# A change to a kernel

A Trainium2 kernel in raw Bass. Each change is traced through the code before it is run; then its result is given, and at the end why.

## The inputs

The reference program's inputs, by name, type and shape:

~~~text
x: float32 [12500, 256]
src: int32 [200000]
dst: int32 [200000]
edge_weight1: float32 [200000, 1]
L0_gnn_Wq: float32 [256, 256]
L0_gnn_Wk: float32 [256, 256]
L0_gnn_Wv: float32 [256, 256]
L0_gnn_Wp: float32 [256, 256]
L0_gnn_bp: float32 [256]
L0_gnn_ln1_g: float32 [256]
L0_gnn_ln1_b: float32 [256]
L0_gnn_ln2_g: float32 [256]
L0_gnn_ln2_b: float32 [256]
L0_gnn_W1: float32 [256, 1024]
L0_gnn_b1: float32 [1024]
L0_gnn_W2: float32 [1024, 256]
L0_gnn_b2: float32 [256]
L1_gnn_W_lin: float32 [256, 256]
L1_gnn_b_lin: float32 [256]
L1_gnn_W_gat: float32 [256, 256]
L1_gnn_attn_l: float32 [8, 32]
L1_gnn_attn_r: float32 [8, 32]
L1_gnn_gat_bias: float32 [256]
~~~

## The kernel

This version passes the check below. Parts that the changes do not touch are left out, as marked.

~~~python
from contextlib import ExitStack
import concourse.bass as bass
from concourse import mybir
F32 = mybir.dt.float32
I32 = mybir.dt.int32
ALU = mybir.AluOpType
ACT = mybir.ActivationFunctionType
AXX = mybir.AxisListType.X
P = 128
N, D, H, E = 12500, 256, 8, 200000
HD = D // H
FFN = 4 * D
# ... lines 13 to 15 left out
SPAN = 2 * P
NSPAN = -(-E // SPAN)
ST = 8
CH = 2 * ST
RW = CH + 1
# ... lines 21 to 26 left out
BIG = 1.0e30
# ... lines 28 to 31 left out
class Chain:
    def __init__(self, eng, sem, per):
        self.eng, self.sem, self.per, self.k, self.n = eng, sem, per, 0, 0
    def start(self, n):
        self.k, self.n = 0, n
    def did(self, ins):
        ins.then_inc(self.sem, 1)
        self.k += 1
    def sync(self):
        self.eng.wait_ge(self.sem, self.n * self.per + self.k)
    def seq(self, ins):
        self.did(ins)
        self.sync()
    def end(self):
        assert self.k == self.per, (self.k, self.per)
class Blk:
    def __init__(self, n, layer):
        self.n, self.layer, self.c = n, layer, n + layer * NB
        self.par, self.quad, self.half = n % 2, n % 4, n // 2
        self.slot, self.glap = n % RING[layer], n // RING[layer]
        self.live = 0 <= n < NB
# ... lines 53 to 75 left out
def wait(eng, sem, count):
    if isinstance(count, int) and count <= 0:
        return
    eng.wait_ge(sem, count)
def build(nc, x, last, edges, Wq, Wk, Wv, Wp, bp, g1, b1n, g2, b2n, W1, b1, W2, b2,
          Wl, bl, Wg, al, ar, gb, out):
    ctx = ExitStack()
    with ctx:
        def sb(name, shape, dt=F32):
            return ctx.enter_context(nc.sbuf_tensor(name, shape, dt))
        def sem(name):
            return ctx.enter_context(nc.semaphore(name))
        def dram(name, shape):
            return nc.dram_tensor(name, shape, F32, kind="Internal").ap()
        kv_tab = dram("kv_tab", (NPAD, KVW))
        q_tab = dram("q_tab", (NPAD, D))
        h_tab = dram("h_tab", (NPAD, D))
        ft_tab = dram("ft_tab", (NPAD, FTW))
# ... lines 94 to 101 stand in the diff
        tile_of = sb("tile_of", [P, NS])
        same = sb("same", [P, NS])
        tile_row = sb("tile_row", [1, NS], I32)
        endstep = sb("endstep", [1, NT], I32)
        endf = sb("endf", [1, NT])
        last_i = sb("last_i", [P, LC], I32)
        last_t = sb("last_t", [P, LC], I32)
        last_f = sb("last_f", [P, LC])
        last_s = sb("last_s", [P, LC])
        mhalf = sb("mhalf", [P, 1])
        GW = max(RING[0] * CH * KVW, RING[1] * CH * FTW)
        Gf = sb("Gf", [P, GW])[:, :]
        rows = [[Gf[:, k * CH * w:(k + 1) * CH * w].rearrange("p (c w) -> p c w", c=CH) for k in range(n)]
                for n, w in ((RING[0], KVW), (RING[1], FTW))]
        ef = sb("ef", [P, NB, CH, 4], I32)
        qs = sb("qs", [P, ST, D])
        oh = sb("oh", [P, 4, CH, P])
        oht = sb("oht", [P, 2, 4, P])
        oh0 = sb("oh0", [P, 2, 2])
        prod = sb("prod", [P, 2, 2, D])
        absd = sb("absd", [P, 2, 4, P])
        ev = sb("ev", [P, 4, 2, HV])
        acc = sb("acc", [P, 2, ST, HV])
        accr = sb("accr", [P, HV])
# ... lines 126 to 146 stand in the diff
        used = [0]
        def carve(n):
            a = used[0]
            used[0] += n
            assert used[0] <= GW
            return Gf[:, a:a + n]
        st = sb("st", [P, 4, 6])
        mv = sb("mv", [P, 4, 2])
# ... lines 155 to 175 left out
        dloc, lk = [ef[:, :, :, k].bitcast(F32) for k in (1, 2)]
        ohf = oh[:, :, :, :].rearrange("p a c n -> p (a c n)")
        accf = acc[:, :, :, :].rearrange("p a s n -> p (a s n)")
        cmp_ = [(ohf if c < 4 else accf)[:, (c % 4) * NS:(c % 4 + 1) * NS] for c in range(LC)]
        cmpe = [ev[:, :, :, :].rearrange("p a k n -> p (a k n)")[:, c * NT:(c + 1) * NT] for c in range(LC)]
        S_ = {}
        for name in """const_made gather_free stats_made setup_loaded path_dve path_pe w_loaded
            q_x0 q_x1 q_x2 q_x3 q_dve q_rstd q_relu q_tr q_hT q_mm q_ka q_st0 q_st1 q_st2 q_st3 q_vq
            m_w m_wge m_acc m_h m_x m_dve0 m_dve1 m_dve2 m_dve3 m_var1 m_var2 m_var3 m_rs1 m_rs2 m_rs3
            m_tr0 m_tr1 m_tr2 m_tr3 m_cp0 m_cp1 m_cp2 m_cp3 m_mm0 m_mm1 m_mm2 m_mm3 m_w1 m_gelu
            m_sxh m_sft m_rdacc m_fo m_xb m_hb m_h1b f_in0 f_in1 f_in2 f_in3 f_dve f_st0 f_st1""".split():
# ... lines 187 to 201 stand in the diff
        block = ctx.enter_context(nc.Block())
        def hc(ap):
            return ap.rearrange("p (h c) -> p h c", h=H)
        def hv(ap):
            return ap.rearrange("p (h w) -> p h w", h=H)
        @block.sync
        def _(sp):
            sp.dma_start(last_i[:, :], last.rearrange("(p c) -> p c", c=LC)).then_inc(S_["setup_loaded"], 16)
            for w, src in ((w_v, Wv), (w_kq[:, :, 0:D], Wk), (w_kq[:, :, D:2 * D], Wq)):
                sp.dma_start(w, src.rearrange("(k p) n -> p k n", p=P)).then_inc(S_["w_loaded"], 16)
            def q_load(t, k):
                wait(sp, S_["q_dve"], QN * (t - 3))
# ... lines 214 to 240 left out
            def q_rows(layer, B, s, t):
                tab, w = (q_tab, D) if layer == 0 else (er_tab, H)
                wait(sp, E_["qexp"], (B.c - 1) * ST + s + 1)
# ... lines 244 to 250 left out
            def edge_phase(layer):
# ... lines 252 to 254 left out
                for b in range(NB):
                    B, ahead = Blk(b, layer), Blk(b + 2, layer)
                    for s in range(ST):
                        q_rows(layer, B, s, tile(B, s))
                        if layer == 0 and ahead.live:
                            edge_rows(ahead, s, tile(ahead, s))
                for par in range(2):
                    sp.wait_ge(acs[layer][par], 16 * ST * (NB // 2))
# ... lines 263 to 271 left out
            def m_turn(t):
                if not isinstance(t, int) or t < NT:
                    wait(sp, S_["m_rdacc"], t)
                    e = sp.value_load(endstep[0:1, bass.ds(t, 1)], min_val=0, max_val=NS - 1)
                    sp.dma_start(at_in, sums[bass.ds(e * P, P), :]).then_inc(S_["m_acc"], 16)
                    wait(sp, S_["m_hb"], t)
                    sp.dma_start(ht, h_tab[bass.ds(t * P, P), :]).then_inc(S_["m_h"], 16)
                if not isinstance(t, int) or 2 <= t <= NT + 1:
                    wait(sp, S_["m_xb"], t - 2)
# ... lines 281 to 293 left out
            def f_load(t, k):
                wait(sp, S_["f_dve"], FIN * (t - 3))
# ... lines 296 to 307 left out
                f_turn(t, t)
            with sp.Fori(1, (NT - 3) // 4) as i:
                for k in range(4):
                    f_turn(4 * i + k, k)
            for t in range((NT - 3) // 4 * 4, NT):
                f_turn(t, t % 4)
            for par in range(2):
                sp.wait_ge(S_[f"f_st{par}"], 16 * (NT // 2))
# ... lines 316 to 327 stand in the diff
                      allow_small_or_imprecise_dtypes=True).then_inc(cm, 1)
            pool.iota(spanid[:, :], [[1, LC]], base=0, channel_multiplier=LC,
                      allow_small_or_imprecise_dtypes=True).then_inc(cm, 1)
            def rstd(k, ready, n, done):
# ... lines 332 to 338 stand in the diff
                tab = (kv_tab, ft_tab)[layer]
                ring = RING[layer]
                def turn(B):
                    if not B.live:
                        return
                    if layer == 0:
                        pool.wait_ge(efl[B.quad], 16 * ST * (B.n // 4 + 1))
                    for c in range(CH):
                        if c % 2 == 0 and B.n >= ring:
                            pool.wait_ge(E_["ev_made"], (B.c - ring) * ST + c // 2 + 1)
# ... lines 349 to 359 left out
            def m_turn(t):
                if on(2, t):
                    pool.wait_ge(S_["m_dve1"], M1 * (t - 2) + M1)
                    wait(pool, S_["m_dve2"], M2 * (t - 3) + 1)
                    pool.tensor_tensor(h1b, h1, v_b2, ALU.add).then_inc(S_["m_h1b"], 1)
# ... lines 365 to 367 left out
                if on(2, t):
                    pool.wait_ge(S_["m_x"], 16 * (t - 1))
                    wait(pool, S_["m_dve2"], M2 * (t - 3) + 5)
                    pool.tensor_tensor(xb, xt, v_b2n, ALU.add).then_inc(S_["m_xb"], 1)
                if on(0, t):
                    pool.wait_ge(S_["m_h"], 16 * (t + 1))
                    wait(pool, S_["m_dve1"], M1 * (t - 1) + 1)
                    pool.tensor_tensor(hb, ht, v_bp, ALU.add).then_inc(S_["m_hb"], 1)
            m_turns(pool, m_turn)
            pool.wait_ge(S_["m_sxh"], 16 * NT)
            pool.wait_ge(S_["m_sft"], 32 * NT)
            edge_phase(1)
        @block.scalar
# ... lines 381 to 387 stand in the diff
                    act.wait_ge(S_["q_dve"], QN * (t + 1))
                    wait(act, S_[f"q_st{a}"], 48 * laps[0])
                    act.activation(hts[a], qns[a], ACT.Relu).then_inc(S_["q_relu"], 1)
                if not isinstance(t, int) or 1 <= t <= NT:
                    act.wait_ge(S_["q_tr"], t)
                    wait(act, S_["q_mm"], t - 4)
                    copy(hTs[b], bank[b % 2][:, 0:D], S_["q_hT"])
                if not isinstance(t, int) or t >= 2:
                    act.wait_ge(S_["q_mm"], t - 1)
                    wait(act, S_[f"q_st{c}"], 48 * laps[2])
                    copy(kvos[c][:, 0:D], bank[2 + c % 2][:, 0:D], S_["q_ka"])
                    act.activation(qos[c], bank[2 + c % 2][:, D:2 * D], ACT.Copy,
                                   scale=float(HD) ** -0.5).then_inc(S_["q_ka"], 1)
            tiles(act, q_turn)
            def distances(B, g):
                if B.layer == 0 and g == 0:
                    act.wait_ge(E_["dloc_made"], B.n + 1)
                for k in range(4):
                    act.activation(absd[:, g % 2, k, :], lane[:, :], ACT.Abs, scale=-1.0,
                                   bias=dloc[:, B.n, 4 * g + k:4 * g + k + 1]).then_inc(E_["ohd"], 1)
            def onehots(B, g):
                act.wait_ge(E_["ohd"], 16 * B.c + 4 * g + 4)
                act.activation(oh[:, B.quad, 4 * g:4 * g + 4, :].rearrange("p c n -> p (c n)"),
                               absd[:, g % 2, :, :].rearrange("p c n -> p (c n)"), ACT.Relu, scale=-1.0,
                               bias=ones[:, 0:1]).then_inc(E_["oh_made"], 1)
            def turned(B, g):
                act.wait_ge(E_["oht_tr"], B.c * 4 + g + 1)
                if g == 2:
                    act.wait_ge(E_["oh0_made"], 2 * B.c + 2)
                copy(oht[:, g % 2, :, :].rearrange("p c n -> p (c n)"), bank[g % 2][:, :], E_["oht_cp"])
            def first_node(B):
                act.wait_ge(E_["oht_cp"], B.c * 4 + 1)
                copy(oh0[:, B.par, 0:1], oht[:, 0, 0, 0:1], E_["oh0_made"])
# ... lines 421 to 429 stand in the diff
                     bank[7][0:1, 0:3 * P].rearrange("p (q h c) -> p q h c", q=3, c=CH), E_["rows_cp"])
            def entering(B):
                act.wait_ge(E_["row"], ROW * B.c + 2)
                copy(xy[0:1, 0, :].rearrange("p (h c) -> p h c", c=CH),
# ... lines 434 to 444 stand in the diff
            def sum_store(layer, B, s):
                act.wait_ge(E_["accd"], B.c * ST + s + 1)
                act.dma_start(sums[bass.ds((B.n * ST + s) * P, P), :],
                              acc[:, B.par, s, :]).then_inc(acs[layer][B.par], 16)
            def edge_phase(layer):
                def turn(B):
                    A = B.on(-1)
                    for s in range(ST):
# ... lines 453 to 461 stand in the diff
                            C, r = step_at(B, s + 4)
                            if C.live:
                                turned(C, r // 2)
                            C, r = step_at(B, s + 6)
                            if C.live:
                                distances(C, r // 2)
                        else:
                            C, r = step_at(B, s + 5)
                            if C.live:
                                onehots(C, r // 2)
                        C, r = step_at(B, s - 14)
                        if C.live:
                            sum_store(layer, C, r)
                        if s == 1 and A.live:
                            entering(A)
                        if s == 3 and A.live:
                            weights(A)
# ... lines 479 to 489 left out
            def m_turn(t):
                if on(2, t):
                    act.wait_ge(S_["m_tr1"], t - 1)
                    copy(h1T, bank[4][:, 0:D], S_["m_cp1"])
                if on(4, t):
                    u = t - 4
                    act.wait_ge(S_["m_mm3"], u + 1)
                    wait(act, S_["m_sft"], 32 * u)
                    copy(hv(fo[:, 0:HV])[:, :, 0:HD], hv(bank[7][:, 0:D]), S_["m_fo"])
                    copy(fo[:, HV:FTW], bank[7][:, D:D + H], S_["m_fo"])
                    copy(ero, bank[7][:, D + H:D + 2 * H], S_["m_fo"])
                if on(2, t):
                    u = t - 2
                    for f in range(FC):
                        if f % 4 == 0:
                            act.wait_ge(S_["m_w1"], 2 * u + f // 4 + 1)
                        act.activation(gT[:, f * P:(f + 1) * P], bank[2 + f // 4][:, (f % 4) * P:(f % 4 + 1) * P],
                                       ACT.Gelu, bias=v_b1[:, f:f + 1]).then_inc(S_["m_gelu"], 1)
                if on(0, t):
                    act.wait_ge(S_["m_tr0"], t + 1)
                    copy(atT, bank[4][:, 0:D], S_["m_cp0"])
                if on(3, t):
                    u = t - 3
                    act.wait_ge(S_["m_tr2"], u + 1)
                    act.activation(h2T, bank[5][:, 0:D], ACT.Relu).then_inc(S_["m_cp2"], 1)
                    act.wait_ge(S_["m_mm2"], u + 1)
                    for c in range(2):
                        act.activation(hlT[:, c * P:(c + 1) * P], bank[6][:, c * P:(c + 1) * P], ACT.Identity,
                                       bias=v_bl[:, c:c + 1]).then_inc(S_["m_cp3"], 1)
            m_turns(act, m_turn)
            edge_phase(1)
        @block.tensor
        def _(pe):
            def mm(o, a, r, first=True, end=True):
# ... lines 524 to 530 stand in the diff
                for k in range(2):
                    mm(bank[4 + k][:, 0:half], ones[:, :], cmp_[c][:, k * half:(k + 1) * half],
                       c == 0, c == LC - 1)
                m = mm(bank[6][:, 0:NT], ones[:, :], cmpe[c], c == 0, c == LC - 1)
            m.then_inc(S_["path_pe"], 1)
            pe.wait_ge(S_["w_loaded"], 48)
            def q_turn(t, slots, laps):
                _, b, c = slots
                if not isinstance(t, int) or 1 <= t <= NT:
                    pe.wait_ge(S_["q_relu"], t)
                    wait(pe, S_["q_hT"], t - 2)
                    tr(bank[b % 2][:, 0:P], hts[b][:, 0:P])
                    tr(bank[b % 2][:, P:D], hts[b][:, P:D]).then_inc(S_["q_tr"], 1)
                if not isinstance(t, int) or t >= 2:
                    pe.wait_ge(S_["q_hT"], t - 1)
                    wait(pe, S_["q_vq"], t - 3)
                    wait(pe, S_["q_ka"], 2 * (t - 3))
                    for k in range(2):
                        mm(bank[2 + c % 2][:, :], hTs[c][:, k * P:(k + 1) * P], w_kq[:, k, :], k == 0, k == 1)
                    for k in range(2):
                        m = mm(bank[4 + c % 2][:, 0:D], hTs[c][:, k * P:(k + 1) * P], w_v[:, k, :], k == 0, k == 1)
                    m.then_inc(S_["q_mm"], 1)
            tiles(pe, q_turn)
            def turns(B, g):
                pe.wait_ge(E_["oh_made"], B.c * 4 + g + 1)
                for k in range(4):
                    m = tr(bank[g % 2][:, k * P:(k + 1) * P], oh[:, B.quad, 4 * g + k, :])
                m.then_inc(E_["oht_tr"], 1)
            def spread(layer, B, s):
                if s % 2 == 0:
                    pe.wait_ge(E_["oht_cp"], B.c * 4 + s // 2 + 1)
                pe.wait_ge(qld[s], 16 * (B.c + 1))
                if layer == 0:
                    wait(pe, E_["prodd"], B.c * ST + s - 1)
                elif s == 0:
                    wait(pe, E_["smade"], B.c - 1)
                for k in range(2):
                    a = oht[:, (s // 2) % 2, 2 * (s % 2) + k, :]
                    if layer == 0:
                        m = mm(bank[2 + s % 2][:, k * D:(k + 1) * D], a, qs[:, s, :])
                    else:
                        c = 2 * s + k
                        m = mm(bank[2 + B.par][:, c * H:(c + 1) * H], a, qs[:, s, 0:H])
                m.then_inc(E_["qexp"], 1)
            def agg(B, s):
                pe.wait_ge(E_["ev_made"], B.c * ST + s + 1)
                o = bank[4 + s % 2][:, 0:HV]
                mm(o, oh[:, B.quad, 2 * s, :], ev[:, s % 4, 0, :], True, False)
# ... lines 579 to 603 stand in the diff
                    for s in range(ST):
                        if s == 0 and A.live:
                            scores_turned(A)
                        if s % 2 == 0:
                            C, r = step_at(B, s + 4)
                            if C.live:
                                turns(C, r // 2)
                        C, r = step_at(B, s + 2)
                        if C.live:
                            spread(layer, C, r)
                        C, r = step_at(B, s - 12)
                        if C.live:
                            agg(C, r)
                        if s == 0 and A.live:
                            row_values(A)
                        if s == 1 and A.live:
# ... lines 620 to 627 stand in the diff
                for g in range(2):
                    turns(z, g)
                for s in range(2):
                    spread(layer, z, s)
                for b in range(NB + 2):
                    turn(Blk(b, layer))
            edge_phase(0)
            pe.wait_ge(S_["m_w"], 16 * 15)
            pe.wait_ge(S_["m_wge"], 1)
            def m_turn(t):
                def turned(b, at_, src, done):
                    tr(bank[b][:, at_:at_ + P], src[:, 0:P])
                    tr(bank[b][:, at_ + P:at_ + D], src[:, P:D]).then_inc(done, 1)
                def product(o, a, w, done):
                    for c in range(2):
                        m = mm(o, a[:, c * P:(c + 1) * P], w[:, c, :], c == 0, c == 1)
# ... lines 644 to 647 left out
                if on(4, t):
# ... lines 649 to 651 left out
                    wait(pe, S_["m_fo"], 3 * u)
                    product(bank[7][:, 0:D + 2 * H], hlT, w_ge, S_["m_mm3"])
                if on(2, t):
                    u = t - 2
                    pe.wait_ge(S_["m_cp1"], u + 1)
                    for f in range(FC):
                        for c in range(2):
                            m = mm(bank[2 + f // 4][:, (f % 4) * P:(f % 4 + 1) * P],
# ... lines 660 to 665 left out
                if on(2, t):
                    wait(pe, S_["m_dve2"], M2 * (u - 1) + 1)
                    for f in range(FC):
                        pe.wait_ge(S_["m_gelu"], FC * u + f + 1)
                        m = mm(bank[1][:, 0:D], gT[:, f * P:(f + 1) * P], w_2[:, f, :], f == 0, f == FC - 1)
# ... lines 671 to 674 left out
                if on(0, t):
                    pe.wait_ge(S_["m_cp0"], t + 1)
                    wait(pe, S_["m_dve1"], M1 * (t - 1) + 1)
                    product(bank[0][:, 0:D], atT, w_p, S_["m_mm0"])
                if on(3, t):
                    pe.wait_ge(S_["m_cp2"], t - 2)
                    for k in range(2):
                        for c in range(2):
                            m = mm(bank[6][:, k * P:(k + 1) * P], w_l[:, c, k * P:(k + 1) * P],
                                   h2T[:, c * P:(c + 1) * P], c == 0, c == 1)
                    m.then_inc(S_["m_mm2"], 1)
            m_turns(pe, m_turn)
            edge_phase(1)
# ... lines 688 to 702 stand in the diff
            c0.seq(V.tensor_copy(last_f[:, :], last_t[:, :]))
            c0.seq(V.tensor_tensor(last_s[:, :], last_f[:, :], spanid[:, :], ALU.add))
            for c in range(LC):
                V.tensor_scalar(cmp_[c], steps[:, :], last_s[:, c:c + 1], None,
                                ALU.is_gt).then_inc(S_["path_pe"], 1)
                V.tensor_scalar(cmpe[c], steps[:, 0:NT], last_f[:, c:c + 1], None,
                                ALU.is_ge).then_inc(S_["path_pe"], 1)
            dve.wait_ge(S_["path_pe"], 2 * LC + 1)
            half = NS // 2
            for k in range(2):
                c0.seq(V.tensor_tensor(tile_of[:, k * half:(k + 1) * half], steps[:, k * half:(k + 1) * half],
                                       bank[4 + k][:, 0:half], ALU.subtract))
            c0.seq(V.memset(same[:, 0:1], 0.0))
            c0.seq(V.tensor_tensor(same[:, 1:NS], tile_of[:, 1:NS], tile_of[:, 0:NS - 1], ALU.is_equal))
            c0.seq(V.tensor_tensor(endf[:, :], bank[6][0:1, 0:NT], steps[0:1, 0:NT], ALU.add))
            c0.seq(V.tensor_copy(endstep[:, :], endf[:, :]))
            fresh(c0)
            V.tensor_copy(tile_row[:, :], tile_of[0:1, :]).then_inc(S_["path_dve"], 1)
            cq = Chain(dve, S_["q_dve"], QN)
            def q_turn(t, slots, laps):
                if not isinstance(t, int) or t < NT:
# ... lines 724 to 726 left out
                    wait(dve, S_["q_relu"], t - 3)
                    cq.seq(V.bn_stats(st[:, 0, :], xts[a]))
                    dve.sem_inc(S_["stats_made"], 1)
                    cq.seq(V.bn_aggr(mv[:, 0, :], st[:, 0, :]))
                    V.tensor_scalar(vr[:, 0:1], mv[:, 0, 1:2], EPS, None, ALU.add).then_inc(S_["q_rstd"], 1)
                    dve.wait_ge(S_["q_rstd"], 2 * t + 2)
                    cq.did(V.tensor_scalar(qns[a], xts[a], mv[:, 0, 0:1], vr[:, 1:2],
                                           ALU.subtract, ALU.mult))
                    cq.end()
                if not isinstance(t, int) or t >= 2:
                    dve.wait_ge(S_["q_mm"], t - 1)
                    c = slots[2]
                    wait(dve, S_[f"q_st{c}"], 48 * laps[2])
# ... lines 740 to 742 left out
            def places(B):
                dve.wait_ge(efl[B.quad], 16 * ST * (B.n // 4 + 1))
                dst = ef[:, B.n, :, 1]
                V.tensor_tensor(lk[:, B.n, :], dst, ef[:, B.n, :, 2], ALU.not_equal).then_inc(E_["lk_made"], 1)
                V.scalar_tensor_tensor(
                    dloc[:, B.n, :].rearrange("p (s k) -> p s k", k=2),
                    tile_of[:, B.n * ST:(B.n + 1) * ST].unsqueeze(2).to_broadcast([P, ST, 2]), -float(P),
                    dst.rearrange("p (s k) -> p s k", k=2), ALU.mult, ALU.add).then_inc(E_["dloc_made"], 1)
            def outside(B):
# ... lines 752 to 755 left out
                V.scalar_tensor_tensor(mt[:, 0, :], dloc[:, B.n, :], -float(P - 1), dloc[:, B.n, :],
                                       ALU.add, ALU.mult).then_inc(E_["mt_made"], 1)
            def mask(layer, B):
                dve.wait_ge(E_["mt_made"], B.c + 1)
                if layer == 0:
                    V.tensor_scalar(mt[:, 1, :], mt[:, 0, :], 0.0, -BIG, ALU.is_gt,
                                    ALU.mult).then_inc(E_["mt2_made"], 1)
                else:
                    V.tensor_scalar(bm[:, B.quad, :], mt[:, 0, :], 0.0, -BIG, ALU.is_gt,
                                    ALU.mult).then_inc(E_["bm_made"], 1)
            def bias(B):
# ... lines 767 to 777 stand in the diff
                dve.wait_ge(E_["qexp"], u + 1)
                V.tensor_tensor(prod[:, s % 2, :, :], rows[0][B.slot][:, 2 * s:2 * s + 2, 0:D],
                                bank[2 + s % 2][:, :].rearrange("p (k n) -> p k n", k=2),
                                ALU.mult).then_inc(E_["prodd"], 1)
            def reduce(B, s):
                dve.wait_ge(E_["prodd"], B.c * ST + s + 1)
                V.tensor_reduce(hc(sred[:, :])[:, :, 2 * s:2 * s + 2].rearrange("p h c -> p c h"),
                                prod[:, s % 2, :, :].rearrange("p k (h w) -> p k h w", h=H), AXX,
                                ALU.add).then_inc(E_["redd"], 1)
            def scores(layer, B):
                dve.wait_ge(E_["bm_made"], B.c + 1)
                if layer == 0:
                    dve.wait_ge(E_["redd"], B.c * ST + ST)
                else:
                    dve.wait_ge(E_["sadd"], 2 * B.n + 2)
                V.tensor_tensor(hc(S[:, :]), hc((sred, slk)[layer][:, :]),
                                bm[:, B.quad, :].unsqueeze(1).to_broadcast([P, H, CH]),
                                ALU.add).then_inc(E_["smade"], 1)
            def el_er(B):
                dve.wait_ge(gat[1][B.slot][0], 16 * CH * (B.glap + 1))
                dve.wait_ge(E_["qexp"], B.c * ST + ST)
                V.tensor_tensor(hc(sred[:, :]), rows[1][B.slot][:, :, HV:FTW].rearrange("p c h -> p h c"),
                                bank[2 + B.par][:, 0:P].rearrange("p (c h) -> p h c", h=H),
                                ALU.add).then_inc(E_["sadd"], 1)
            def leaky(B):
# ... lines 803 to 845 stand in the diff
                    dve.wait_ge(E_["accd"], B.c * ST)
                V.tensor_tensor(hv(accr[:, :]), hv(acc[:, 1 - B.par, ST - 1, :]),
                                rm[:, B.par, :].unsqueeze(2).to_broadcast([P, H, HD + 1]),
                                ALU.mult).then_inc(E_["resc"], 1)
            def weigh(layer, B, s):
                if s == 0:
                    dve.wait_ge(E_["ex_made"], B.c + 1)
                val = rows[0][B.slot][:, 2 * s:2 * s + 2, KVW - HV:KVW] if layer == 0 else \
                    rows[1][B.slot][:, 2 * s:2 * s + 2, 0:HV]
                V.tensor_tensor(ev[:, s % 4, :, :].rearrange("p k (h w) -> p k h w", h=H),
                                val.rearrange("p k (h w) -> p k h w", h=H),
                                hc(ex[:, B.par, :])[:, :, 2 * s:2 * s + 2].rearrange("p h k -> p k h")
                                .unsqueeze(3).to_broadcast([P, 2, H, HD + 1]),
                                ALU.mult).then_inc(E_["ev_made"], 1)
            def add(layer, B, s):
                dve.wait_ge(E_["agg"], B.c * ST + s + 1)
                if s:
                    prev = acc[:, B.par, s - 1, :]
                    dve.wait_ge(E_["accd"], B.c * ST + s)
                else:
                    prev = accr[:, :]
                    dve.wait_ge(E_["resc"], B.c + 1)
                    wait(dve, acs[layer][B.par], 16 * ST * B.half)
                V.scalar_tensor_tensor(acc[:, B.par, s, :], prev, same[:, B.n * ST + s:B.n * ST + s + 1], bank[4 + s % 2][:, 0:HV],
                                       ALU.mult, ALU.add).then_inc(E_["accd"], 1)
            def edge_phase(layer):
                def turn(B):
                    A, C = B.on(-1), B.on(2)
                    for s in range(ST):
                        V_, v = step_at(B, s - 12)
                        W_, w = step_at(B, s - 13)
                        if B.live:
                            if layer == 0:
# ... lines 879 to 884 stand in the diff
                            rescaled(A)
# ... lines 886 to 898 stand in the diff
                            elif s == 7:
                                leaky(B)
                        if s == 1 and A.live:
                            row_scans(A)
                        if C.live:
                            if s == 4 and layer == 0:
                                places(C)
# ... lines 906 to 909 left out
                            if s == 7 and layer == 0:
                                bias(C)
                        if W_.live:
                            add(layer, W_, w)
                        if s == 7 and B.live:
                            scores(layer, B)
                for b in range(2):
# ... lines 917 to 921 left out
                    if layer == 0:
                        bias(z)
# ... lines 924 to 927 left out
            c1 = Chain(dve, E_["init1"], 99)
            c1.start(0)
            c1.seq(V.memset(fo[:, 0:HV], 1.0))
            for c in range(2):
                for k, v in enumerate((v_al, v_ar)):
                    c1.seq(V.tensor_tensor(wtmp, w_ge[:, c, 0:D], v, ALU.mult))
                    c1.seq(V.tensor_reduce(w_ge[:, c, D + k * H:D + (k + 1) * H], hv(wtmp), AXX, ALU.add))
            dve.sem_inc(S_["m_wge"], 1)
            def stats(ch, k, src):
                ch.seq(V.bn_stats(st[:, k, :], src))
                dve.sem_inc(S_["stats_made"], 1)
                ch.seq(V.bn_aggr(mv[:, k, :], st[:, k, :]))
                V.tensor_scalar(vr[:, 2 * k:2 * k + 1], mv[:, k, 1:2], EPS, None, ALU.add).then_inc(S_[f"m_var{k}"], 1)
            def centre(ch, k, src, g, dst):
                ch.seq(V.scalar_tensor_tensor(dst, src, mv[:, k, 0:1], g, ALU.subtract, ALU.mult))
            def scale(ch, k, src, b, dst, n):
                dve.wait_ge(S_[f"m_rs{k}"], n + 1)
                ch.seq(V.scalar_tensor_tensor(dst, src, vr[:, 2 * k + 1:2 * k + 2], b, ALU.mult, ALU.add))
            def m_turn(t):
                if on(0, t):
                    ch = Chain(dve, S_["m_dve0"], M0)
                    ch.start(t)
                    dve.wait_ge(S_["m_acc"], 16 * (t + 1))
                    ch.seq(V.tensor_scalar(den[:, 0:H], hv(at_in)[:, :, HD], 1e-30, None, ALU.max))
                    ch.seq(V.reciprocal(den[:, H:2 * H], den[:, 0:H]))
                    wait(dve, S_["m_tr0"], t)
                    V.tensor_tensor(hv(at), hv(at_in)[:, :, 0:HD],
                                    den[:, H:2 * H].unsqueeze(2).to_broadcast([P, H, HD]),
                                    ALU.mult).then_inc(S_["m_rdacc"], 1)
                    ch.end()
                if on(3, t):
                    u = t - 3
                    ch = Chain(dve, S_["m_dve2"], M2)
                    ch.start(u)
                    dve.wait_ge(S_["m_mm1"], u + 1)
                    dve.wait_ge(S_["m_h1b"], u + 1)
                    ch.seq(V.tensor_tensor(z, bank[1][:, 0:D], h1b, ALU.add))
                    stats(ch, 2, z)
                    centre(ch, 2, z, v_g2, z2)
                if on(4, t):
                    dve.wait_ge(S_["m_tr3"], t - 3)
                    wait(dve, S_["m_sxh"], 16 * (t - 4))
                    V.tensor_tensor(xh, bank[5][:, D:2 * D], xm, ALU.add).then_inc(S_["m_dve3"], 1)
                    dve.wait_ge(S_["m_dve3"], t - 3)
                if on(3, t):
                    dve.wait_ge(S_["m_xb"], u + 1)
                    scale(ch, 2, z2, xb, xm, u)
                    stats(ch, 3, xm)
                if on(1, t):
                    c1_ = Chain(dve, S_["m_dve1"], M1)
# ... lines 978 to 980 left out
                    c1_.did(V.tensor_tensor(y, bank[0][:, 0:D], hb, ALU.add))
                if on(3, t):
                    dve.wait_ge(S_["m_rs3"], u + 1)
                    wait(dve, S_["m_tr2"], u)
                    ch.seq(V.tensor_scalar(h2, xm, mv[:, 3, 0:1], vr[:, 7:8], ALU.subtract, ALU.mult))
                    ch.end()
                if on(1, t):
# ... lines 988 to 990 left out
                    wait(dve, S_["m_tr1"], t - 1)
                    wait(dve, S_["m_h1b"], t - 1)
                    scale(c1_, 1, y2, v_b1n, h1, t - 1)
                    c1_.end()
# ... lines 995 to 998 left out
            cf = Chain(dve, S_["f_dve"], FIN)
            def f_turn(t, k, lap):
                par = k % 2
                cf.start(t)
                dve.wait_ge(S_[f"f_in{k}"], 32 * (lap + 1))
                wait(dve, S_[f"f_st{par}"], 16 * (2 * lap + k // 2))
                a, d, o = fin_a[par], fin_d[par], fin_o[par]
                cf.seq(V.tensor_scalar(d[:, 0:H], hv(fin_in[k])[:, :, HD], 1e-30, None, ALU.max))
                cf.seq(V.reciprocal(d[:, H:2 * H], d[:, 0:H]))
                cf.seq(V.tensor_tensor(hv(a), hv(fin_in[k])[:, :, 0:HD],
                                       d[:, H:2 * H].unsqueeze(2).to_broadcast([P, H, HD]), ALU.mult))
                cf.seq(V.tensor_tensor(o, a, v_gb, ALU.add))
                cf.seq(V.scalar_tensor_tensor(a, o, 0.01, o, ALU.mult, ALU.max))
                cf.seq(V.tensor_tensor(o, a, fin_xh[k], ALU.add))
                cf.end()
# ... lines 1014 to 1023 left out
def kernel(**inputs):
# ... lines 1025 to 1034 left out
    bias = np.concatenate([a["edge_weight1"].reshape(-1).view(np.int32), i32(pad + SPAN, 0)])
    edges = np.stack([src, dst, prev, bias], -1).reshape(NSPAN + 1, 2, P, 4).transpose(0, 2, 1, 3)
# ... lines 1037 to 1046 left out
~~~

## The check

Each version is built for the chip and then run in the instruction-level simulator with its race detector on. The run must end, and the outputs must be finite and agree with the reference within bounds. A version can fail by a data race, a semaphore race, a deadlock, NaN or inf, wrong values, a read of memory that it has not written, or a refusal by the build. The simulator fills memory that was never written with NaN and refuses most reads of bytes that still belong to an earlier tile.

## Change 1, to the kernel above

~~~diff
--- before.py
+++ after.py
@@ -94,8 +94,10 @@
         er_tab = dram("er_tab", (NPAD, H))
         xh_tab = dram("xh_tab", (NPAD, D))
         sums = dram("sums", (NS * P, HV))
-        ident = sb("ident", [P, P])
+        tri = sb("tri", [P, 3 * P + 1])
+        ident, upto, after = tri[:, 0:P], tri[:, P + 1:2 * P + 1], tri[:, 2 * P + 1:3 * P + 1]
         ones = sb("ones", [P, P])
+        mones = sb("mones", [1, P])
         lane = sb("lane", [P, P])
         steps = sb("steps", [P, NS])
         spanid = sb("spanid", [P, LC])
@@ -126,21 +128,20 @@
         mt = sb("mt", [P, 2, CH])
         bm = sb("bm", [P, 4, CH])
         arep = sb("arep", [P, P])
-        ats = sb("ats", [P, P + 1])
-        wa = sb("wa", [P, 1])
+        lnk = sb("lnk", [P, 3 * P + 1])
         sred = sb("sred", [P, P])
         slk = sb("slk", [P, P])
         S = sb("S", [P, P])
-        scan1 = sb("scan1", [P, P])
+        scan1 = sb("scan1", [P, P + 1])
         scan2 = sb("scan2", [P, P + 1])
         wlf = sb("wlf", [1, 3, H * RW + 1])
         U = sb("U", [1, H * RW + 1])
         Y = sb("Y", [1, H * RW + 1])
-        ct = sb("ct", [1, H])
         xy = sb("xy", [1, 2, P])
-        rx = sb("rx", [1, H])
-        rexp = sb("rexp", [1, H])
+        rx = sb("rx", [P, H])
+        rexp = sb("rexp", [P, H])
         rm = sb("rm", [P, 2, H])
+        mx = sb("mx", [P, P])
         df = sb("df", [P, P])
         ex = sb("ex", [P, 2, P])
         bank = [ctx.enter_context(nc.psum_tensor(f"bank{i}", [P, 512], F32)) for i in range(8)]
@@ -187,15 +188,15 @@
             S_[name] = sem(name)
         E_ = {}
         for name in """dloc_made lk_made mt_made mt2_made bm_made arep_made pat ats_made ohd oh_made oht_tr
-            oht_cp oh0_made qexp prodd redd sadd smade s_tr scan_a rows_mm rows_cp row xy_cp cols_mm scan_b rx_made
-            r_exp r_mm rm_made m_tr dmade ex_made ev_made agg accd resc init0 init1""".split():
+            oht_cp oh0_made qexp prodd redd sadd smade s_tr scan_a rows_mm rows_cp row xy_cp cols_mm carried scan_b rx_made
+            r_exp rm_made m_tr dmade ex_made ev_made agg accd resc init0 init1""".split():
             E_[name] = sem(name)
         qld = [sem(f"qld{s}") for s in range(ST)]
         efl = [sem(f"efl{k}") for k in range(4)]
         acs = [[sem(f"acs{layer}{p}") for p in range(2)] for layer in range(2)]
         gat = [[[sem(f"gat{p}_{s}") for s in range(ST)] for p in range(2)],
                [[sem(f"gath{k}")] for k in range(RING[1])]]
-        ROW = 4
+        ROW = 2
         M0, M1, M2 = 2, 5, 8
         QN = 3
         FIN = 6
@@ -316,12 +317,18 @@
         @block.gpsimd
         def _(pool):
             cm = S_["const_made"]
-            pool.memset(ident[:, :], 0.0).then_inc(cm, 1)
+            pool.memset(tri[:, 0:P + 1], 0.0).then_inc(cm, 1)
+            pool.memset(tri[:, P + 1:3 * P + 1], 1.0).then_inc(cm, 1)
             pool.memset(ones[:, :], 1.0).then_inc(cm, 1)
             pool.memset(mhalf[:, :], -0.5).then_inc(cm, 1)
-            pool.wait_ge(cm, 3)
+            pool.memset(mones[:, :], -1.0).then_inc(cm, 1)
+            pool.wait_ge(cm, 5)
             pool.affine_select(out=ident[:, :], in_=ident[:, :], compare_op=ALU.not_equal, fill=1.0,
                                base=0, pattern=[[-1, P]], channel_multiplier=1).then_inc(cm, 1)
+            pool.affine_select(out=upto[:, :], in_=upto[:, :], compare_op=ALU.is_ge, fill=0.0,
+                               base=0, pattern=[[1, P]], channel_multiplier=-1).then_inc(cm, 1)
+            pool.affine_select(out=after[:, :], in_=after[:, :], compare_op=ALU.is_ge, fill=0.0,
+                               base=-1, pattern=[[-1, P]], channel_multiplier=1).then_inc(cm, 1)
             pool.iota(lane[:, :], [[1, P]], base=0, channel_multiplier=0,
                       allow_small_or_imprecise_dtypes=True).then_inc(cm, 1)
             pool.iota(steps[:, :], [[1, NS]], base=0, channel_multiplier=0,
@@ -332,7 +339,7 @@
                 pool.wait_ge(ready, n + 1)
                 pool.tensor_tensor(vr[:, 2 * k + 1:2 * k + 2], vr[:, 2 * k:2 * k + 1], mhalf[:, :],
                                    ALU.pow).then_inc(done, 1)
-            pool.wait_ge(cm, 7)
+            pool.wait_ge(cm, 11)
             with pool.Fori(0, NT) as t:
                 rstd(0, S_["q_rstd"], 2 * t, S_["q_rstd"])
             def edge_phase(layer):
@@ -381,7 +388,7 @@
         def _(act):
             def copy(o, i_, s):
                 act.activation(o, i_, ACT.Copy).then_inc(s, 1)
-            act.wait_ge(S_["const_made"], 7)
+            act.wait_ge(S_["const_made"], 11)
             def q_turn(t, slots, laps):
                 a, b, c = slots
                 if not isinstance(t, int) or t < NT:
@@ -421,9 +428,13 @@
                 act.activation(oh0[:, B.par, 1:2], oht[:, 0, 0, 0:1], ACT.Identity, scale=-1.0,
                                bias=ones[:, 0:1]).then_inc(E_["oh0_made"], 1)
             def links(B):
+                if B.layer == 0:
+                    act.wait_ge(E_["lk_made"], B.n + 1)
+                act.activation(hc(arep[:, :]), lk[:, B.n, :].unsqueeze(1).to_broadcast([P, H, CH]), ACT.Copy,
+                               scale=-BIG).then_inc(E_["arep_made"], 1)
+            def link_sums(B):
                 act.wait_ge(E_["pat"], B.c + 1)
-                act.activation(ats[:, 0:P], bank[7][:, 0:P], ACT.Copy,
-                               accum_out=wa[:, 0:1]).then_inc(E_["ats_made"], 1)
+                copy(lnk[:, :], bank[7][:, 0:3 * P + 1], E_["ats_made"])
             def row_values(B):
                 act.wait_ge(E_["rows_mm"], B.c + 1)
                 copy(wlf[0:1, :, 1:].rearrange("p q (h c) -> p q h c", c=RW)[:, :, :, 0:CH],
@@ -434,11 +445,17 @@
                      U[0:1, 0:H * RW].rearrange("p (h c) -> p h c", c=RW)[:, :, 0:CH], E_["xy_cp"])
                 copy(xy[0:1, 1, :].rearrange("p (h c) -> p h c", c=CH),
                      Y[0:1, 1:].rearrange("p (h c) -> p h c", c=RW)[:, :, 1:RW], E_["xy_cp"])
+            def carried(B):
+                copy(wlf[0:1, 1, 0:H * RW].rearrange("p (h c) -> p h c", c=RW)[:, :, 0],
+                     U[0:1, 0:H * RW].rearrange("p (h c) -> p h c", c=RW)[:, :, CH], E_["carried"])
             def rescale(B):
-                act.wait_ge(E_["row"], ROW * B.c + 3)
-                act.activation(rx[:, :], ct[:, :], ACT.Relu).then_inc(E_["rx_made"], 1)
+                act.wait_ge(E_["scan_b"], 2 * B.c + 2)
+                act.activation(rx[:, :], bank[7][:, 392:392 + H], ACT.Relu).then_inc(E_["rx_made"], 1)
                 act.wait_ge(E_["rx_made"], B.c + 1)
                 act.activation(rexp[:, :], rx[:, :], ACT.Exp, scale=-1.0).then_inc(E_["r_exp"], 1)
+                act.wait_ge(E_["r_exp"], B.c + 1)
+                act.activation(rm[:, B.par, :], rexp[:, :], ACT.Identity, scale=oh0[:, B.par, 0:1],
+                               bias=oh0[:, B.par, 1:2]).then_inc(E_["rm_made"], 1)
             def weights(B):
                 act.wait_ge(E_["dmade"], B.c + 1)
                 act.activation(ex[:, B.par, :], df[:, :], ACT.Exp).then_inc(E_["ex_made"], 1)
@@ -453,9 +470,13 @@
                         if s == 1 and A.live:
                             row_values(A)
                         if s == 2 and A.live:
+                            carried(A)
+                        if s == 3 and A.live:
                             rescale(A)
+                        if s == 4 and B.live:
+                            links(B)
                         if s == 6 and B.live:
-                            links(B)
+                            link_sums(B)
                             if B.on(1).live:
                                 first_node(B.on(1))
                         if s % 2 == 0:
@@ -524,7 +545,7 @@
                 return nc.tensor.matmul(o, a, r, start=first, stop=end)
             def tr(o, i_):
                 return nc.tensor.transpose(o, i_, ident[:, :])
-            pe.wait_ge(S_["const_made"], 7)
+            pe.wait_ge(S_["const_made"], 11)
             pe.wait_ge(S_["path_pe"], 2 * LC)
             half = NS // 2
             for c in range(LC):
@@ -579,25 +600,27 @@
                 mm(o, oh[:, B.quad, 2 * s + 1, :], ev[:, s % 4, 1, :], False, True).then_inc(E_["agg"], 1)
             def scores_turned(B):
                 pe.wait_ge(E_["smade"], B.c + 1)
-                tr(bank[6][:, 1:P + 1], S[:, :]).then_inc(E_["s_tr"], 1)
+                tr(bank[6][:, 0:P], S[:, :]).then_inc(E_["s_tr"], 1)
             def row_values(B):
                 pe.wait_ge(E_["scan_a"], 2 * B.c + 2)
-                for q, v in enumerate((wa[:, 0:1], scan1[:, P - 1:P], scan2[:, 0:1])):
+                for q, v in enumerate((lnk[:, 2 * P:2 * P + 1], scan1[:, P:P + 1], scan2[:, 0:1])):
                     m = mm(bank[7][0:1, q * P:(q + 1) * P], v, ident[:, :])
                 m.then_inc(E_["rows_mm"], 1)
             def columns(B):
                 pe.wait_ge(E_["xy_cp"], 2 * B.c + 2)
+                u_ = U[0:1, 0:H * RW].rearrange("p (h c) -> p h c", c=RW)[:, :, 0]
+                y_ = Y[0:1, 1:].rearrange("p (h c) -> p h c", c=RW)[:, :, 0]
+                mm(bank[7][:, 392:392 + H], ones[0:1, :], y_, True, False)
+                mm(bank[7][:, 392:392 + H], mones[0:1, :], u_, False, True)
                 mm(bank[7][:, 384:385], xy[0:1, 0, :], ones[0:1, 0:1])
                 mm(bank[7][:, 385:386], xy[0:1, 1, :], ones[0:1, 0:1]).then_inc(E_["cols_mm"], 1)
             def maxima_turned(B):
                 pe.wait_ge(E_["scan_b"], 2 * B.c + 2)
-                tr(bank[6][:, 2 * P:3 * P], scan2[:, 1:P + 1]).then_inc(E_["m_tr"], 1)
-            def rescale(B):
-                pe.wait_ge(E_["r_exp"], B.c + 1)
-                mm(bank[7][:, 392:392 + H], ones[0:1, :], rexp[0:1, :]).then_inc(E_["r_mm"], 1)
+                tr(bank[6][:, 2 * P:3 * P], scan1[:, 1:P + 1]).then_inc(E_["m_tr"], 1)
             def links_turned(B):
                 pe.wait_ge(E_["arep_made"], B.c + 1)
-                tr(bank[7][:, 0:P], arep[:, :]).then_inc(E_["pat"], 1)
+                wait(pe, E_["rx_made"], B.c)
+                mm(bank[7][:, 0:3 * P + 1], arep[:, :], tri[:, :]).then_inc(E_["pat"], 1)
             def edge_phase(layer):
                 def turn(B):
                     A = B.on(-1)
@@ -620,8 +643,6 @@
                             columns(A)
                         if s == 2 and A.live:
                             maxima_turned(A)
-                        if s == 3 and A.live:
-                            rescale(A)
                         if s == 5 and B.live:
                             links_turned(B)
                 z = Blk(0, layer)
@@ -688,15 +709,14 @@
         @block.vector
         def _(dve):
             V = nc.vector
-            dve.wait_ge(S_["const_made"], 7)
+            dve.wait_ge(S_["const_made"], 11)
             dve.wait_ge(S_["setup_loaded"], 16)
             def fresh(ch):
                 ch.did(V.memset(wlf[:, :, :], -BIG))
-                ch.did(V.memset(bank[6][:, 0:1], -BIG))
                 ch.seq(V.memset(acc[:, 1, ST - 1, :], 0.0))
             c0 = Chain(dve, E_["init0"], 99)
             c0.start(0)
-            c0.did(V.memset(ats[:, P:P + 1], 0.0))
+            c0.did(V.memset(scan1[:, 0:1], -BIG))
             for kvo in kvos:
                 c0.did(V.memset(kvo[:, D:KVW], 1.0))
             c0.seq(V.tensor_scalar(last_t[:, :], last_i[:, :], 7, None, ALU.logical_shift_right))
@@ -767,11 +787,6 @@
                 dve.wait_ge(E_["mt2_made"], B.n + 1)
                 V.tensor_tensor(bm[:, B.quad, :], mt[:, 1, :], ef[:, B.n, :, 3].bitcast(F32),
                                 ALU.add).then_inc(E_["bm_made"], 1)
-            def links(B):
-                if B.layer == 0:
-                    dve.wait_ge(E_["lk_made"], B.n + 1)
-                V.tensor_scalar(hc(arep[:, :]), lk[:, B.n, :].unsqueeze(1).to_broadcast([P, H, CH]),
-                                -BIG, None, ALU.mult).then_inc(E_["arep_made"], 1)
             def product(B, s):
                 u = B.c * ST + s
                 dve.wait_ge(gat[0][B.slot][s], 32 * (B.glap + 1))
@@ -803,43 +818,35 @@
                 dve.wait_ge(E_["sadd"], 2 * B.n + 1)
                 V.scalar_tensor_tensor(slk[:, :], sred[:, :], 0.2, sred[:, :],
                                        ALU.mult, ALU.max).then_inc(E_["sadd"], 1)
-            def chunk_scans(B):
+            def chunk_scan(B):
                 dve.wait_ge(E_["s_tr"], B.c + 1)
                 dve.wait_ge(E_["ats_made"], B.c + 1)
-                V.tensor_tensor_scan(scan1[:, :], ats[:, 0:P], bank[6][:, 1:P + 1], -BIG,
+                V.tensor_tensor_scan(scan1[:, 1:P + 1], lnk[:, 0:P], bank[6][:, 0:P], -BIG,
                                      ALU.add, ALU.max).then_inc(E_["scan_a"], 1)
-                V.tensor_tensor_scan(scan2[:, P::-1], ats[:, P::-1], bank[6][:, P::-1], -BIG,
+            def chunk_maxima(B):
+                dve.wait_ge(E_["scan_a"], 2 * B.c + 1)
+                V.tensor_tensor_scan(scan2[:, P::-1], lnk[:, P::-1], scan1[:, P::-1], -BIG,
                                      ALU.add, ALU.max).then_inc(E_["scan_a"], 1)
             def row_scans(B):
-                r = Chain(dve, E_["row"], ROW)
-                r.start(B.c)
                 dve.wait_ge(E_["rows_cp"], B.c + 1)
                 w_, l_, f_ = [wlf[0:1, q, :] for q in range(3)]
                 n = H * RW
-                r.did(V.tensor_tensor_scan(U[0:1, 0:n], w_[:, 0:n], l_[:, 0:n], -BIG, ALU.add, ALU.max))
-                r.seq(V.tensor_tensor_scan(Y[0:1, n:0:-1], w_[:, n:0:-1], f_[:, n:0:-1], -BIG,
-                                           ALU.add, ALU.max))
-                u_ = U[0:1, 0:n].rearrange("p (h c) -> p h c", c=RW)
-                y_ = Y[0:1, 1:].rearrange("p (h c) -> p h c", c=RW)
-                r.did(V.tensor_tensor(ct[:, :], y_[:, :, 0], u_[:, :, 0], ALU.subtract))
-                r.did(V.tensor_copy(l_[:, 0:n].rearrange("p (h c) -> p h c", c=RW)[:, :, 0], u_[:, :, CH]))
-                r.end()
-            def whole_scans(B):
+                V.tensor_tensor_scan(U[0:1, 0:n], w_[:, 0:n], l_[:, 0:n], -BIG,
+                                     ALU.add, ALU.max).then_inc(E_["row"], 1)
+                V.tensor_tensor_scan(Y[0:1, n:0:-1], w_[:, n:0:-1], f_[:, n:0:-1], -BIG,
+                                     ALU.add, ALU.max).then_inc(E_["row"], 1)
+            def from_left(B):
                 dve.wait_ge(E_["cols_mm"], B.c + 1)
-                V.tensor_tensor_scan(scan1[:, :], ats[:, 0:P], bank[6][:, 1:P + 1], bank[7][:, 384:385],
-                                     ALU.add, ALU.max).then_inc(E_["scan_b"], 1)
+                V.scalar_tensor_tensor(mx[:, :], lnk[:, P + 1:2 * P + 1], bank[7][:, 384:385], scan2[:, 1:P + 1],
+                                       ALU.add, ALU.max).then_inc(E_["scan_b"], 1)
+            def from_right(B):
                 dve.wait_ge(E_["scan_b"], 2 * B.c + 1)
-                V.tensor_tensor_scan(scan2[:, P:0:-1], ats[:, P:0:-1], scan1[:, P - 1::-1],
-                                     bank[7][:, 385:386], ALU.add, ALU.max).then_inc(E_["scan_b"], 1)
+                V.scalar_tensor_tensor(scan1[:, 1:P + 1], lnk[:, 2 * P + 1:3 * P + 1], bank[7][:, 385:386], mx[:, :],
+                                       ALU.add, ALU.max).then_inc(E_["scan_b"], 1)
             def below_maximum(B):
                 dve.wait_ge(E_["m_tr"], B.c + 1)
                 V.tensor_tensor(df[:, :], S[:, :], bank[6][:, 2 * P:3 * P],
                                 ALU.subtract).then_inc(E_["dmade"], 1)
-            def rescale(B):
-                dve.wait_ge(E_["r_mm"], B.c + 1)
-                dve.wait_ge(E_["oh0_made"], 2 * B.c + 2)
-                V.tensor_scalar(rm[:, B.par, :], bank[7][:, 392:392 + H], oh0[:, B.par, 0:1],
-                                oh0[:, B.par, 1:2], ALU.mult, ALU.add).then_inc(E_["rm_made"], 1)
             def rescaled(B):
                 dve.wait_ge(E_["rm_made"], B.c + 1)
                 if B.n:
@@ -879,6 +886,10 @@
                                 product(B, s)
                             elif s == 7:
                                 el_er(B)
+                        if s == 0 and A.live:
+                            chunk_scan(A)
+                        if s == 2 and A.live:
+                            from_left(A)
                         if s == 3 and A.live:
                             below_maximum(A)
                         if s == 5 and A.live:
@@ -886,13 +897,9 @@
                         if V_.live:
                             weigh(layer, V_, v)
                         if s == 0 and A.live:
-                            chunk_scans(A)
+                            chunk_maxima(A)
                         if s == 2 and A.live:
-                            whole_scans(A)
-                        if s == 4 and A.live:
-                            rescale(A)
-                        if s == 4 and B.live:
-                            links(B)
+                            from_right(A)
                         if B.live:
                             if layer == 0:
                                 reduce(B, s)
~~~

### Trace

1. The hunks in order:
   - `ident` becomes a view of `tri` [P,385], beside `upto` and `after`; `mones` is new.
   - `ats`/`wa` become `lnk` [P,385]; `scan1` gains a column; `ct` goes; `rx`/`rexp` become [P,H]; `mx` is new.
   - Semaphore `r_mm` goes, `carried` arrives; `ROW` goes from 4 to 2.
   - Pool builds the constants; `const_made` waits go from 7 to 11.
   - ACT takes over `links`, the carry and the whole of `rescale`; `link_sums` copies bank 7.
   - PE: bank 6 columns 0:P, the `tri` matmul, y-u into bank 7 392:400, and the wait on `rx_made`.
   - DVE: `fresh` loses its bank 6 memset, `scan1[:, 0:1]` is set, `chunk_scan`/`chunk_maxima`/`from_left`/`from_right` replace the scans, and the calls move.

2. Constants. Is 11 reachable, and is every byte of `tri` written? Five memsets (tri 0:129, tri 129:385, ones, mhalf, mones) precede `wait_ge(cm, 5)`. Three affine_selects and three iotas (lane, steps, spanid) make 11. The memsets cover 0:385 without a gap. `upto` keeps 1 where j-p>=0, and `after` where p-j-1>=0. Column 128 is never selected and stays 0. The count is exact.

3. The link matmul gives `lnk[m,n] = sum_p arep[p,m]*tri[p,n]`. Columns 0:128 are the transpose and column 128 is 0. Columns 129:257 are inclusive prefix sums, so column 256 = 2P is the total, formerly `wa`. Columns 257:385 are sums over p>n. The output takes 385*4 = 1540 bytes, inside a 2 KiB bank. The largest magnitude is 1.28e32, finite in fp32.

4. Does column 384 of this matmul destroy the value that `columns` put at 384? `links_turned(B)` runs at s=5 after `wait(pe, E_["rx_made"], B.c)`. For B.c=1 that is `rescale` of block 0, which first waits `scan_b` >= 2, so `from_left` and `from_right` have read 384 and 385. ACT's own read of 392:400 carries the `rx_made` increment. At B.c=0 the wait is skipped and nothing has been stored there. In layer 1, B.c=NB asks for the NB increments of layer 0. The overwrite is late enough.

5. Other bank 7 pairs: ACT's `link_sums` copy increments `ats_made`, which `chunk_scan` waits for; PE `row_values` waits `scan_a`. The rows are read by ACT before `rows_cp`, then come DVE `row`, ACT `xy_cp` and PE `columns`. `rescale` reads only after both `scan_b` increments, so ACT and DVE do not meet in the bank. In `columns`, 392:400 gets start and then accumulate; the next starts at 384 and 385 clear bits and not data, as the Trainium skill's PSUM page says, and that group is already complete. Bank 7 is ordered.

6. Scans. `scan1[n+1]` is the prefix maximum with links. `scan2` runs from index P down: `lnk[P]`=0 with `scan1[P]`, then `lnk[n]` with `scan1[n]`, and at index 0 `lnk[0]` with `scan1[0]` = -BIG. All three operands have 129 elements. `scan2[n+1]` is the maximum of the chunk's own run, and `scan2[0]` the value leaving left, as before. `from_left` adds the prefix link sum to x, `from_right` the sum over p>n to y; these are the contributions the old seeded scans passed along. Columns P of `scan1` and 2P of `lnk` feed the rows. The values agree.

7. Buffer reuse. `scan1[1:]` is rewritten by `from_right` after PE read column P, through `cols_mm`. The next `chunk_scan` follows `below_maximum`, which waited `m_tr`. `lnk` of B is written after `pat`, hence after `scan_b` of A. `mx` stays on DVE, with a `scan_b` wait between its write and read. U and Y are read by PE before `cols_mm`, which DVE awaits before its next `row_scans`.

8. `carried` is never awaited; can DVE's next U scan read an old carry? ACT issues `carried(A)` at s=2 and `row_values(B)` in the following turn, whose `rows_cp` DVE awaits. The Trainium skill gives ScalarE a strict FIFO queue. Between the two, ACT waits on its own later increment, `rx_made`, and `rescale` also sets off a long round through `rm_made`. The kernel's old DVE copy of the carry likewise had no wait on its fourth `row` increment, and that version passed. The carry's read of U follows `entering`'s wait for 2*B.c+2; with ROW=2 both scans are included. A residual doubt remains, without a failing order shown.

9. The removed wait on `oh0_made`: who now protects `oh0` for `rescale`? `first_node(n)` precedes `turned(n,2)` on ACT, which waits `oh0_made` >= 2*n.c+2 at s=0 of turn n. `rescale(n)` is at s=3 of turn n+1. The slot's next writer, `first_node(n+2)`, is at s=6 of that turn. `rm[par]` is rewritten two blocks on, after a `scan_b` that DVE issues after `rescaled`. `rexp` is awaited through `r_exp`.

10. `links` on ACT: layer 0 waits `lk_made` at B.n+1; layer 1 finds all of `lk` already awaited. `arep` was last read by PE before `pat(A)`, which ACT awaited.

11. Deadlock in a middle turn: ACT s=3 needs DVE s=2; DVE `from_left` needs PE s=1; PE needs ACT's `entering` at s=1. PE agg at s=2 needs the weigh after `from_left`, which needs only PE s=1. ACT's turned at s=2 needs PE's first action of s=2. PE s=5 needs ACT s=3 and s=4. DVE `rescaled` at s=5 needs ACT s=3. At s=0 `chunk_scan` needs `scores_turned`, PE's first action; `row_values` needs `chunk_maxima`, after a weigh that waits on no later PE step. The drain turn B=NB has A live and runs the same chain. No cycle.

12. Legality: `from_left` has two SBUF tensors at partition 0 and a PSUM pointer scalar, which the Trainium skill's PSUM page does not count as a tensor input. ACT takes scale and bias as [128,1] pointers. Pool touches SBUF alone. Growth is 1028+512+1020+4+512-32 = 3044 bytes per partition; the total cannot be formed here.

13. Forecast: a pass. The riskiest access is the carry into `wlf`, closed by ACT's later waits and `rows_cp`; after it comes the overwrite of bank 7 column 384, closed by `wait(pe, E_["rx_made"], B.c)`. The unformed space total is the remaining risk.

Verdict before the run: it passes the check (chance of passing: 86 in 100).

### Result

The version passed the check. It also gave the right result on a Trainium2 chip.

## Why change 1 passed

A near version failed with a data race:

~~~text
PsumBankConflict: PSUM bank conflict (core 0): Activation READ(bank7) and the earlier DVE READ(bank7) both use PSUM bank 7, partitions 0-31, and nothing orders them: the earlier instruction is DVE instruction #563 and engine Activation is only synchronized with DVE instructions through #561.
[cut]
~~~

From that version to this one:

~~~diff
--- before.py
+++ after.py
@@ -450,5 +450,5 @@
                      U[0:1, 0:H * RW].rearrange("p (h c) -> p h c", c=RW)[:, :, CH], E_["carried"])
             def rescale(B):
-                act.wait_ge(E_["cols_mm"], B.c + 1)
+                act.wait_ge(E_["scan_b"], 2 * B.c + 2)
                 act.activation(rx[:, :], bank[7][:, 392:392 + H], ACT.Relu).then_inc(E_["rx_made"], 1)
                 act.wait_ge(E_["rx_made"], B.c + 1)
@@ -472,4 +472,5 @@
                         if s == 2 and A.live:
                             carried(A)
+                        if s == 3 and A.live:
                             rescale(A)
                         if s == 4 and B.live:
@@ -619,5 +620,5 @@
             def links_turned(B):
                 pe.wait_ge(E_["arep_made"], B.c + 1)
-                wait(pe, E_["scan_b"], 2 * B.c)
+                wait(pe, E_["rx_made"], B.c)
                 mm(bank[7][:, 0:3 * P + 1], arep[:, :], tri[:, :]).then_inc(E_["pat"], 1)
             def edge_phase(layer):
~~~

The weakest place is bank 7. After `columns`, DVE reads it in `from_left` (`bank[7][:, 384:385]`) and `from_right` (`bank[7][:, 385:386]`). ACT now reads `bank[7][:, 392:392 + H]` in `rescale`. The columns are disjoint, but the Trainium skill's PSUM page says that two engines on one bank and quadrant at once collide, reads against reads included. That rule decides the case, and the message applies it to two reads.

What holds is `act.wait_ge(E_["scan_b"], 2 * B.c + 2)`. Each block adds two increments, one from each DVE read, so ACT starts after both.

The near version had `act.wait_ge(E_["cols_mm"], B.c + 1)` there. `from_left` waits for the same count, so one PE increment released both engines. The message reports an Activation read against DVE instruction #563, with ACT synchronized only through #561; the DVE side is likely `from_left` or `from_right`, as the message names no line.

In the kernel before the change, ACT's `rescale` read `ct` in SBUF behind a `row` wait, and DVE itself read columns 392 to 399, so this ACT and DVE pair did not exist.

The trace in hindsight. The forecast was right. Step 5 decided it: "`rescale` reads only after both `scan_b` increments, so ACT and DVE do not meet in the bank" is the guard that the near version lacked. Recounted: 5 + 3 + 3 = 11 constants, 385 × 4 = 1540 bytes, and growth of 3044 bytes per partition. Step 13 put the carry into `wlf` first, while the near version's run shows the bank 7 read pair as the place that broke. The pass settles, for the check, the carry doubt left open in step 8 and the space total left unformed in step 12; the correct result on the chip agrees.

To carry over. When a change moves a PSUM read to another engine, check that it is ordered, by its own wait or through other waits, against the other engine's reads of the same bank and quadrant, even at different columns; a wait on the matmul that filled the bank releases both readers together.
